# Rescheduling the two layer-norm statistics passes: smaller x load groups, first-pass statistics spread over seven ticks, second pass moved later

A Trainium2 kernel in raw Bass, reviewed for correctness before it was run.

## The reference

~~~python
import numpy as np
import jax
import jax.numpy as jnp
def _softmax(x, axis=-1):
    return jax.nn.softmax(x, axis=axis)
def _gelu(x):
    return jax.nn.gelu(x, approximate=True)
def _silu(x):
    return jax.nn.silu(x)
def _sigmoid(x):
    return jax.nn.sigmoid(x)
def _layernorm(x, axis=-1, eps=1e-05):
    m = jnp.mean(x, axis=axis, keepdims=True)
    v = jnp.var(x, axis=axis, keepdims=True)
    return (x - m) / jnp.sqrt(v + eps)
def _scatter_add(tgt, idx, src, axis=0):
    return tgt.at[idx].add(src)
def _segment_sum(src, seg, n):
    return jax.ops.segment_sum(src, seg, n)
kernel_name = 'mk_adj_preln_d2_adj_r2_09d77f'
def setup_inputs(seed: int=0):
    np.random.seed(seed)
    _w = jnp.asarray
    def _rec_inputs():
        import jax
        import jax.numpy as jnp
        _gk = jax.random.key(seed)
        x = -0.0002928 + 1 * jax.random.normal(jax.random.fold_in(_gk, 1), (32, 256, 128), jnp.float32)
        _a = jax.random.bernoulli(jax.random.fold_in(_gk, 2), 0.015625, (256, 256))
        _a = jnp.logical_or(_a, jnp.swapaxes(_a, -1, -2))
        _a = jnp.logical_or(_a, jnp.eye(256, dtype=bool))
        _af = _a.astype(jnp.float32)
        adj = _af
        return (x, adj)
    x, adj = _rec_inputs()
    def _L0_gnn_setup():
        import jax, jax.numpy as jnp
        import numpy as np
        ALPHA = 0.2
        key = jax.random.key(seed)
        k1, k2, k3, k4 = jax.random.split(key, 4)
        B, N, Fin, Fout = (8, 1024, 128, 128)
        h = jax.random.normal(k1, (B, N, Fin), dtype=jnp.float32)
        adj = jax.random.randint(k2, (N, N), 0, 2).astype(jnp.float32)
        adj = jnp.maximum(adj, jnp.eye(N, dtype=jnp.float32))
        def xavier(k, shape, gain=1.414):
            fan_in, fan_out = (shape[0], shape[1])
            a = gain * np.sqrt(6.0 / (fan_in + fan_out))
            return jax.random.uniform(k, shape, dtype=jnp.float32, minval=-a, maxval=a)
        W = xavier(k3, (Fin, Fout))
        a = xavier(k4, (2 * Fout, 1))
        return {'h': h, 'adj_matrix': adj, 'W': W, 'a': a}
    _L0_gnn_all = _L0_gnn_setup()
    _L0_gnn_in = {k: v for k, v in _L0_gnn_all.items() if k in ('W', 'a')}
    del _L0_gnn_all
    def _L1_gnn_setup():
        import jax, jax.numpy as jnp
        import numpy as np
        B, T, D, H = (64, 1024, 128, 128)
        MAX_SKIP = 4
        def _lstm_last(Wih, Whh, bih, bhh, xs):
            N, _, Hd = xs.shape
            bias = bih + bhh
            def step(carry, x_t):
                h, c = carry
                g = x_t @ Wih.T + h @ Whh.T + bias
                i, f, gg, o = jnp.split(g, 4, axis=-1)
                c = jax.nn.sigmoid(f) * c + jax.nn.sigmoid(i) * jnp.tanh(gg)
                h = jax.nn.sigmoid(o) * jnp.tanh(c)
                return ((h, c), None)
            init = (jnp.zeros((N, Hd), xs.dtype), jnp.zeros((N, Hd), xs.dtype))
            (h_last, _), _ = jax.lax.scan(step, init, jnp.swapaxes(xs, 0, 1))
            return h_last
        key = jax.random.key(seed)
        ks = jax.random.split(key, 8)
        s = 0.05
        x = jax.random.normal(ks[0], (B, T, D), jnp.float32)
        adj = jax.random.uniform(ks[1], (T, T), jnp.float32) / T
        Wg0 = jax.random.normal(ks[2], (D, H), jnp.float32) * s
        bg0 = jnp.zeros((H,), jnp.float32)
        Wg1 = jax.random.normal(ks[3], (H, H), jnp.float32) * s
        bg1 = jnp.zeros((H,), jnp.float32)
        Wih = jax.random.normal(ks[4], (MAX_SKIP, 4 * H, H), jnp.float32) * s
        Whh = jax.random.normal(ks[5], (MAX_SKIP, 4 * H, H), jnp.float32) * s
        bih = jax.random.normal(ks[6], (MAX_SKIP, 4 * H), jnp.float32) * s
        bhh = jax.random.normal(ks[7], (MAX_SKIP, 4 * H), jnp.float32) * s
        return dict(x=x, adj=adj, Wg0=Wg0, bg0=bg0, Wg1=Wg1, bg1=bg1, Wih=Wih, Whh=Whh, bih=bih, bhh=bhh)
    _L1_gnn_all = _L1_gnn_setup()
    _L1_gnn_in = {k: v for k, v in _L1_gnn_all.items() if k in ('Wg0', 'bg0', 'Wg1', 'bg1', 'Wih', 'Whh', 'bih', 'bhh')}
    del _L1_gnn_all
    return {'x': x, 'adj': adj, 'L0_gnn_W': _L0_gnn_in['W'], 'L0_gnn_a': _L0_gnn_in['a'], 'L1_gnn_Wg0': _L1_gnn_in['Wg0'], 'L1_gnn_bg0': _L1_gnn_in['bg0'], 'L1_gnn_Wg1': _L1_gnn_in['Wg1'], 'L1_gnn_bg1': _L1_gnn_in['bg1'], 'L1_gnn_Wih': _L1_gnn_in['Wih'], 'L1_gnn_Whh': _L1_gnn_in['Whh'], 'L1_gnn_bih': _L1_gnn_in['bih'], 'L1_gnn_bhh': _L1_gnn_in['bhh']}
def reference(x, adj, L0_gnn_W, L0_gnn_a, L1_gnn_Wg0, L1_gnn_bg0, L1_gnn_Wg1, L1_gnn_bg1, L1_gnn_Wih, L1_gnn_Whh, L1_gnn_bih, L1_gnn_bhh):
    import jax
    import jax.numpy as jnp
    def _L0_gnn_ref(h, adj_matrix, W, a):
        import jax, jax.numpy as jnp
        import numpy as np
        ALPHA = 0.2
        Fout = W.shape[1]
        Wh = jnp.einsum('bnf,fo->bno', h, W)
        a1, a2 = (a[:Fout, 0], a[Fout:, 0])
        s1 = Wh @ a1
        s2 = Wh @ a2
        e = s1[:, :, None] + s2[:, None, :]
        e = jnp.where(e >= 0, e, ALPHA * e)
        e = jnp.where(adj_matrix[None] == 0, -jnp.inf, e)
        attention = jax.nn.softmax(e, axis=-1)
        h_prime = jnp.einsum('bij,bjo->bio', attention, Wh)
        return h_prime
    def _L1_gnn_ref(x, adj, Wg0, bg0, Wg1, bg1, Wih, Whh, bih, bhh):
        import jax, jax.numpy as jnp
        import numpy as np
        B, T, D, H = (64, 1024, 128, 128)
        MAX_SKIP = 4
        def _lstm_last(Wih, Whh, bih, bhh, xs):
            N, _, Hd = xs.shape
            bias = bih + bhh
            def step(carry, x_t):
                h, c = carry
                g = x_t @ Wih.T + h @ Whh.T + bias
                i, f, gg, o = jnp.split(g, 4, axis=-1)
                c = jax.nn.sigmoid(f) * c + jax.nn.sigmoid(i) * jnp.tanh(gg)
                h = jax.nn.sigmoid(o) * jnp.tanh(c)
                return ((h, c), None)
            init = (jnp.zeros((N, Hd), xs.dtype), jnp.zeros((N, Hd), xs.dtype))
            (h_last, _), _ = jax.lax.scan(step, init, jnp.swapaxes(xs, 0, 1))
            return h_last
        h = jax.nn.relu(jnp.einsum('ts,bsh->bth', adj, x @ Wg0 + bg0))
        h = jax.nn.relu(jnp.einsum('ts,bsh->bth', adj, h @ Wg1 + bg1))
        Bv, Tv, Hd = h.shape
        for p in range(1, MAX_SKIP + 1):
            nw = Tv // p
            wins = h[:, :nw * p, :].reshape(Bv * nw, p, Hd)
            last = _lstm_last(Wih[p - 1], Whh[p - 1], bih[p - 1], bhh[p - 1], wins)
            idx = jnp.arange(nw) * p + (p - 1)
            h = h.at[:, idx, :].set(last.reshape(Bv, nw, Hd))
        return h
    h = jnp.maximum(_layernorm(x, axis=-1), 0.0)
    x = x + _L0_gnn_ref(h, adj, L0_gnn_W, L0_gnn_a)
    h = jnp.maximum(_layernorm(x, axis=-1), 0.0)
    x = x + _L1_gnn_ref(h, adj, L1_gnn_Wg0, L1_gnn_bg0, L1_gnn_Wg1, L1_gnn_bg1, L1_gnn_Wih, L1_gnn_Whh, L1_gnn_bih, L1_gnn_bhh)
    return x
_drawn_inputs = setup_inputs
def setup_inputs(seed=0):
    import zlib
    import numpy as np
    out = dict(_drawn_inputs(seed))
    spreads = {'L1_gnn_bg0': (0.0, 0.1), 'L1_gnn_bg1': (0.0, 0.289)}
    factors = {'L1_gnn_Whh': 8.0, 'L1_gnn_bih': 3.65, 'L1_gnn_bhh': 3.596}
    for name, (base, spread) in spreads.items():
        noise = np.random.default_rng([zlib.crc32(name.encode()), seed]).standard_normal(out[name].shape)
        drawn = base * np.exp(spread * noise) if base else spread * noise
        out[name] = jnp.asarray(drawn.astype(out[name].dtype))
    for name, factor in factors.items():
        out[name] = (out[name] * factor).astype(out[name].dtype)
    return out
~~~

## The kernel before

This version passed the check below.

Parts that the change does not touch are left out, as marked.

~~~python
import concourse.bass as bass
from concourse import mybir
from contextlib import ExitStack
def preln_gat_gcn_lstm_kernel(
    nc: bass.Bass,
    x: bass.AP,
    adj: bass.AP,
    adj_t: bass.AP,
    w_gat: bass.AP,
    w_gat_t: bass.AP,
    a_gat: bass.AP,
    w_gcn0: bass.AP,
    b_gcn0: bass.AP,
    w_gcn1: bass.AP,
    b_gcn1: bass.AP,
    w_ih_t: bass.AP,
    w_hh_t: bass.AP,
    b_ih_t: bass.AP,
    b_hh_t: bass.AP,
    out: bass.AP,
):
    fp32 = mybir.dt.float32
    fp32r = mybir.dt.float32r
    ALU = mybir.AluOpType
    ACT = mybir.ActivationFunctionType
    B, N, D = x.shape
    P = 128
    assert D == P and N == 2 * P
    TILES = B * N // P
    PAIRS = B // 2
    NODES = B * N
    QUARTER = TILES // 4
    X_GROUPS = [(0, 4), (4, 4), (8, 8)] + [(c * QUARTER, QUARTER) for c in range(1, 4)]
    FIRST = 3
    PN = 2 * N
    EPS = 1e-5
    SLOPE = 0.2
    SLOPE_RATIO = SLOPE / (1.0 - SLOPE)
    MASKED = -1e30
    SKIPS = 4
    GCN_LOADS = 8
    GATES = 4
    I, F, G, O = range(GATES)
    x_v = x.rearrange("b (u p) f -> p (b u) f", p=P)
    out_v = out.rearrange("b (u p) f -> p (b u) f", p=P)
    ctx = ExitStack()
    with ctx:
        def sb(name, shape, dt=fp32):
            return ctx.enter_context(nc.sbuf_tensor(name, shape, dt))
        def sem(name):
            return ctx.enter_context(nc.semaphore(name))
        xs = sb("xs", [P, TILES, D])
        with ExitStack() as first_skips:
            wl_of = [[first_skips.enter_context(nc.sbuf_tensor(f"wl_{part}0", [P, 2, 2, GATES * D], fp32r))]
                     for part in ("hi", "lo")]
        result0 = sb("result0", [P, 2, 8 * N])
        for part, name in zip(wl_of, ("hi", "lo")):
            part.append(sb(f"wl_{name}1", [P, 2, 2, GATES * D], fp32r))
        work = sb("work", [P, 8192])
        s_hi = sb("s_hi", [P, 4, 512], fp32r)
        s_lo = sb("s_lo", [P, 4, 512], fp32r)
        v_norm = sb("v_norm", [P, 4, D])
        with ExitStack() as raw:
            adj_raw = raw.enter_context(nc.sbuf_tensor("adj_raw", [P, 2, N], fp32))
            adjT_raw = raw.enter_context(nc.sbuf_tensor("adjT_raw", [P, 2, N], fp32))
# ... lines 66 to 88 left out
        bl = sb("bl", [P, SKIPS * GATES])
        stats = sb("stats", [P, 2, TILES, 6])
        shift = sb("shift", [P, 2, TILES])
        scale = sb("scale", [P, 2, TILES])
# ... lines 93 to 96 left out
        half = sb("half", [P, TILES])
        ln_v = sb("ln_v", [P, 4, QUARTER])
        m2 = sb("m2", [P, 4, 4])
        low = sb("low", [P, 4])
# ... lines 101 to 103 left out
        with ExitStack() as early:
            def sb_early(name, shape):
                return early.enter_context(nc.sbuf_tensor(name, shape, fp32))
# ... lines 107 to 113 left out
        with ExitStack() as parts_end:
            h_lo = parts_end.enter_context(nc.sbuf_tensor("h_lo", [P, NODES], fp32r))
# ... lines 116 to 118 left out
        R_C, R_TC, R_IG, R_H = 4, 5, 6, 7
        RUN = [0, 22, 43]
        RUNS = [22, 21, 21]
        def one_row(r):
            return lw[:, 1, r, :]
        ps = ctx.enter_context(nc.psum_tensor("ps", [P, 8, 512], fp32))
# ... lines 125 to 128 left out
        psA = ps[:, 6:8, 0:2 * (D + 2)]
        x_in = [sem(f"x_in{c}") for c in range(len(X_GROUPS))]
        gat_w_in = sem("gat_w_in")
        wext_in = sem("wext_in")
# ... lines 133 to 194 left out
        BESIDE = 4
        TURNED = 4 + F
# ... lines 197 to 213 left out
        ROUNDS = ([(2, 8 * i, 8 * i + 4) for i in range(B // 8)]
                  + [(3, (16 * i, u), (16 * i, u + 1)) for i in range(B // 16) for u in (0, 2)]
                  + [(4, 16 * i, 16 * i + 8) for i in range(B // 16)])
        LAST = 4
        END = len(ROUNDS) - 1
        WITHIN = PAIRS // 2
        SUMMED = [8, 9, 15]
        HALVED = [12, 13, 15, 14]
# ... lines 222 to 269 left out
        result_of = [result[:, i, :] for result in (result0, result1) for i in range(2)]
        def wl(part, p, m):
            return wl_of[part][(p - 1) // 2][:, (p - 1) % 2, m, :]
        block = ctx.enter_context(nc.Block())
        @block.sync
        def _(sp):
            for (lo, cnt), arrived in zip(X_GROUPS, x_in):
                sp.dma_start(xs[:, lo:lo + cnt, :], x_v[:, lo:lo + cnt, :]).then_inc(arrived, 16)
            sp.dma_start(wraw[:, 0], w_ih_t).then_inc(lstm_w_in, 16)
            sp.dma_start(wraw[:, 1], w_hh_t).then_inc(lstm_w_in, 16)
# ... lines 280 to 286 left out
            sp.dma_start(b1_col[:, :], b_gcn1.rearrange("(f o) -> f o", o=1)).then_inc(gcn_w_in, 16)
            def store(q, lo, hi):
                sp.wait_ge(*added(q))
                sp.dma_start(out_v[:, q * 4 + lo:q * 4 + hi, :], xs[:, q * 4 + lo:q * 4 + hi, :]).then_inc(stored, 16)
            for q in range(PAIRS - len(HALVED)):
                store(q, 0, 4)
            for q in HALVED:
                store(q, 0, 2)
            sp.wait_ge(stored, 16 * (PAIRS + len(HALVED)))
        @block.gpsimd
        def _(pool):
            n = 0
            def done(ins):
                nonlocal n
                n += 1
                ins.then_inc(pool_step, 1)
                pool.wait_ge(pool_step, n)
            done(nc.gpsimd.memset(ident[:, :], 0.0))
            nc.gpsimd.affine_select(out=ident[:, :], in_=ident[:, :], compare_op=ALU.not_equal, fill=1.0, base=0,
                                    pattern=[[-1, P]], channel_multiplier=1).then_inc(ident_ok, 1)
            done(nc.gpsimd.memset(b_raw[:, :], 0.0))
            nc.gpsimd.nop().then_inc(b_zero, 1)
            nc.gpsimd.memset(wh[:, :, :, D + 2:D + 3], 1.0)
            nc.gpsimd.memset(ones[:, :].bitcast(fp32), 1.0).then_inc(ones_ok, 1)
            done(nc.gpsimd.memset(half[:, :], -0.5))
            def norm_scale(which, lo, cnt):
                st = stats[:, which, lo:lo + cnt, :]
                me, qe, mo, qo = st[:, :, 1], st[:, :, 2], st[:, :, 4], st[:, :, 5]
                a, b, c, d = (v[:, 0:cnt] for v in (ln_a, ln_b, ln_c, ln_d))
                sc, sh = scale[:, which, lo:lo + cnt], shift[:, which, lo:lo + cnt]
                done(nc.gpsimd.tensor_tensor(b, me, mo, ALU.subtract))
                nc.gpsimd.tensor_tensor(a, qe, qo, ALU.add)
                done(nc.gpsimd.tensor_tensor(d, b, b, ALU.mult))
                nc.gpsimd.tensor_scalar(a, a, 1.0 / D, EPS, ALU.mult, ALU.add)
                done(nc.gpsimd.tensor_scalar(d, d, 0.25, 0.0, ALU.mult, ALU.add))
                nc.gpsimd.tensor_tensor(c, me, mo, ALU.add)
                done(nc.gpsimd.tensor_tensor(a, a, d, ALU.add))
                nc.gpsimd.tensor_scalar(c, c, -0.5, 0.0, ALU.mult, ALU.add)
                done(nc.gpsimd.tensor_tensor(sc, a, half[:, 0:cnt], ALU.pow))
                nc.gpsimd.tensor_tensor(sh, c, sc, ALU.mult).then_inc(ln_ok, cnt // 4)
                pool.wait_ge(ln_ok, which * PAIRS + (lo + cnt) // 4)
            for c, (lo, cnt) in enumerate(X_GROUPS):
                if c < FIRST:
                    pool.wait_ge(ln_var, 2 * c + 2)
                    sc, sh = scale[:, 0, lo:lo + cnt], shift[:, 0, lo:lo + cnt]
                    done(nc.gpsimd.tensor_tensor(sc, ln_v[:, 0, lo:lo + cnt], half[:, 0:cnt], ALU.pow))
                    nc.gpsimd.tensor_tensor(sh, ln_v[:, 2, lo:lo + cnt], sc, ALU.mult).then_inc(ln_ok, cnt // 4)
                else:
                    pool.wait_ge(stats_ok, lo + cnt)
                    norm_scale(0, lo, cnt)
                if c == FIRST - 1:
                    pool.wait_ge(adjT_in, 16)
                    done(nc.gpsimd.tensor_copy(adjT_hi[:, :, :], adjT_raw[:, :, :]))
                    nc.gpsimd.tensor_tensor(adjT_lo[:, :, :], adjT_raw[:, :, :], adjT_hi[:, :, :].bitcast(fp32),
                                            ALU.subtract).then_inc(adjT_ok, 1)
            pool.wait_ge(rs_read, 1)
            done(nc.gpsimd.tensor_copy(rs_full[:, :].bitcast(fp32r), rs_raw[:, :]))
            for b in range(2):
                done(nc.gpsimd.tensor_copy(rs_parts[0:64, b], rs_full[0:64]))
                done(nc.gpsimd.tensor_copy(rs_parts[96:P, b], rs_full[96:P]))
                done(nc.gpsimd.tensor_tensor(rs_parts[64:96, b], rs_raw[64:96], rs_full[64:96], ALU.subtract))
            nc.gpsimd.nop().then_inc(rs_ok, 1)
            pool.wait_ge(gcn_w_in, GCN_LOADS * 16)
            done(nc.gpsimd.tensor_copy(wg_hi[:, :, :], wg_raw[:, :, :]))
            nc.gpsimd.tensor_tensor(wg_lo[:, :, :], wg_raw[:, :, :], wg_hi[:, :, :].bitcast(fp32), ALU.subtract)
            nc.gpsimd.tensor_copy(ident_r[:, :], ident[:, :])
            nc.gpsimd.tensor_tensor(bl[:, :], bl_raw[:, 0], bl_raw[:, 1], ALU.add)
            done(nc.gpsimd.tensor_copy(b_full[:, :].bitcast(fp32r), b_raw[:, :]))
            done(nc.gpsimd.tensor_copy(b0_parts[0:32], b_full[0:32]))
            done(nc.gpsimd.tensor_tensor(b0_parts[32:64], b_raw[32:64], b_full[32:64], ALU.subtract))
            done(nc.gpsimd.tensor_copy(b0_parts[64:P], b_full[64:P]))
            nc.gpsimd.nop().then_inc(b_ok, 1)
            pool.wait_ge(adjT_ok, 1)
            pool.wait_ge(adj_neg_ok, 1)
            for part, placed in ((adjT_hi, adjP_hi), (adjT_lo, adjP_lo)):
                by_t = part[:, :, 0:252].rearrange("p u (a q j) -> p u j q a", q=3, j=4)
                for u in range(2):
                    to = placed[:, u].rearrange("p (j m) -> p j m", j=4)
                    for q in range(3):
                        nc.gpsimd.tensor_copy(to[:, :, RUN[q]:RUN[q] + 21], by_t[:, u, :, q, :].bitcast(fp32))
                ins = nc.gpsimd.tensor_copy(placed.rearrange("p u (j m) -> p u j m", j=4)[:, :, :, 21],
                                            part[:, :, 252:256].bitcast(fp32))
            done(ins)
            nc.gpsimd.nop().then_inc(adjP_ok, 1)
            def split_weights(p, m, c):
                i, j = (p - 1) // 2, (p - 1) % 2
                g = slice(c * 2 * D, (c + 1) * 2 * D)
                done(nc.gpsimd.tensor_copy(wl_of[0][i][:, j, m, g], wraw[:, m, p - 1, g]))
                done(nc.gpsimd.tensor_tensor(wl_of[1][i][:, j, m, g], wraw[:, m, p - 1, g],
                                             wl_of[0][i][:, j, m, g].bitcast(fp32), ALU.subtract))
            pool.wait_ge(lstm_w_in, 32)
            split_weights(1, 0, 0)
            split_weights(1, 0, 1)
            nc.gpsimd.nop().then_inc(wl_ok, 1)
            def second_scale(c):
                pool.wait_ge(stats_ok, TILES + (c + 1) * QUARTER)
                norm_scale(1, c * QUARTER, QUARTER)
            def second_norm(q):
                if q == 0:
                    pool.wait_ge(a_T, PAIRS)
                else:
                    pool.wait_ge(b_lo[0], q)
                for k in range(4):
                    i = q * 4 + k
                    ins = nc.gpsimd.tensor_scalar(v_norm[:, k, :], xs[:, i, :], scale[:, 1, i:i + 1], shift[:, 1, i:i + 1],
                                                  ALU.mult, ALU.add)
                ins.then_inc(b_v, 1)
            second_scale(0)
            second_scale(1)
            pieces = [(p, m, c) for p in range(2, SKIPS + 1) for m in range(2) for c in range(2)]
            for q in range(PAIRS):
                second_norm(q)
                if q in (4, 6):
                    second_scale(q // 2)
                for n_, piece in enumerate(pieces):
                    if 7 + 3 * n_ // 4 == q:
                        split_weights(*piece)
            nc.gpsimd.nop().then_inc(wl_ok, 1)
        @block.scalar
        def _(act):
            act.dma_start(wt[:, :], w_gat_t).then_inc(gat_w_in, 16)
            act.dma_start(a12[:, :], a_gat).then_inc(gat_w_in, 16)
            act.dma_start(wext[:, 1:D + 1], w_gat).then_inc(wext_in, 16)
            act.dma_start(adj_raw[:, :, :], adj.rearrange("(u p) n -> p u n", p=P)).then_inc(adj_in, 16)
            act.dma_start(adjT_raw[:, :, :], adj_t.rearrange("(u p) n -> p u n", p=P)).then_inc(adjT_in, 16)
            act.wait_ge(ident_ok, 1)
            nc.scalar.activation(warm[:, :], ident[:, 0:1], ACT.Relu)
            def normalise(which, q, which_tiles, s_v):
                for k in which_tiles:
                    i = q * 4 + k
                    ins = nc.scalar.activation(v_norm[:, k, :],
                                               xs[:, bass.ds(i, 1), :].rearrange("p o f -> p (o f)"), ACT.Relu,
                                               scale=scale[:, which, bass.ds(i, 1)],
                                               bias=shift[:, which, bass.ds(i, 1)])
                ins.then_inc(s_v, 1)
            def first_norm(t, ph, live):
                if live(0):
                    if isinstance(t, int):
                        act.wait_ge(ln_ok, t + 1 if t < 7 else PAIRS)
                    after(act, a_T, t, 0)
                    normalise(0, t, range(4), a_v)
            def early_a(t, ph, live):
                if live(1):
                    act.wait_ge(a_W, t)
                    after(act, a_att, t - 4, 0)
                    nc.scalar.activation(
                        wh[:, (ph - 1) % 4, :, 0:D + 2].rearrange("p (b u) f -> p b u f", b=2),
                        psW.rearrange("p b (u f) -> p b u f", u=2), ACT.Copy).then_inc(a_wh, 1)
                if live(0):
                    act.wait_ge(a_T, t + 1)
                    after(act, a_S, t, 0)
                    nc.scalar.activation(hT[:, :], psT, ACT.Relu).then_inc(a_hT, 1)
                if live(2):
                    m = (ph - 2) % 4
                    act.wait_ge(a_bias, t - 1)
                    after(act, a_PT, t - 5, 0)
                    for k in range(4):
# ... lines 444 to 452 left out
            def phase_a(t, ph, live):
# ... lines 454 to 456 left out
                late_a(*behind)
                if isinstance(t, int) and t == 4:
                    act.wait_ge(rs_ps, 1)
                    nc.scalar.activation(rs_raw[:, :], ps[:, 7, 0:N], ACT.Copy).then_inc(rs_read, 1)
            act.wait_ge(ones_ok, 1)
            def phase_b(t, ph, live):
# ... lines 463 to 465 left out
                if live(5):
                    for j, g in enumerate((I, G, O)):
                        act.wait_ge(one_gate, t * 3 + (j + 1 - 15))
                        if g == O:
# ... lines 470 to 472 left out
                def part_hi(s):
                    if not live(s):
                        return
                    if s == 4:
                        dst = h_hi[:, bass.ds((t - 4) * PN, PN)]
                    else:
                        dst = s_hi[:, s, :]
# ... lines 480 to 495 left out
            ticks(act, 5, 4, phase_a, beside=phase_b, lag=1)
            ticks(act, 6, 1, phase_b, first=BESIDE)
            act.wait_ge(wl_ok, 2)
            def cell_tanh(r, k, par):
# ... lines 500 to 503 left out
            def gate(r, k, par, g):
# ... lines 505 to 507 left out
                act.wait_ge(c_gate[par], gate_base[r] + before + j + 1)
                if k == 0 and g == O and r > 0:
                    act.wait_ge(c_h[par], h_base[r])
                nc.scalar.activation(lw[:, par, g, 0:cols], ps[:, 4 * par + g, 0:cols],
                                     ACT.Tanh if g == G else ACT.Sigmoid,
                                     bias=bl[:, (p - 1) * GATES + g:(p - 1) * GATES + g + 1]
                                     ).then_inc(c_act[par], 1)
            for r in range(len(ROUNDS)):
                p = steps_of(r)
                for g in (I, G, O):
# ... lines 518 to 521 left out
                else:
                    act.wait_ge(one_h, PAIRS)
                for g in (I, G, O):
                    gate(r, 0, 1, g)
                cell_tanh(r, 0, 1)
                for k in range(1, p):
                    for par in range(2):
                        for g in (I, G, F, O):
                            gate(r, k, par, g)
                        if (k, par) != (p - 1, 1):
                            cell_tanh(r, k, par)
            cell_tanh(len(ROUNDS) - 1, LAST - 1, 1)
            for n_, q in enumerate(SUMMED):
                act.wait_ge(e_sum, n_ + 1)
                nc.scalar.activation(xs[:, q * 4:q * 4 + 4, :].rearrange("p k f -> p (k f)"), ps[:, bank_out(q), :],
                                     ACT.Copy).then_inc(e_out, 1)
            for q in HALVED:
                act.wait_ge(*added(q))
                act.dma_start(out_v[:, q * 4 + 2:q * 4 + 4, :], xs[:, q * 4 + 2:q * 4 + 4, :]).then_inc(stored, 16)
        @block.vector
        def _(dve):
            def first_statistics(c, part=0):
                dve.wait_ge(x_in[c], 16)
                for k in range(min(8, X_GROUPS[c][1])):
                    i = X_GROUPS[c][0] + part * 8 + k
                    nc.vector.bn_stats(stats[:, 0, i, :], xs[:, i, :]).then_inc(stats_ok, 1)
            def first_variance(c):
                lo, cnt = X_GROUPS[c]
                st = stats[:, 0, lo:lo + cnt, :]
                me, qe, mo, qo = st[:, :, 1], st[:, :, 2], st[:, :, 4], st[:, :, 5]
                a, b, m, d = (ln_v[:, k, lo:lo + cnt] for k in range(4))
                dve.wait_ge(stats_ok, lo + cnt)
                nc.vector.tensor_tensor(b, me, mo, ALU.subtract).then_inc(ln_step, 1)
                nc.vector.tensor_tensor(a, qe, qo, ALU.add).then_inc(ln_step, 1)
                nc.vector.tensor_tensor(m, me, mo, ALU.add).then_inc(ln_step, 1)
                dve.wait_ge(ln_step, 5 * c + 1)
                nc.vector.scalar_tensor_tensor(d, b, 0.25, b, ALU.mult, ALU.mult).then_inc(ln_step, 1)
                dve.wait_ge(ln_step, 5 * c + 3)
                nc.vector.tensor_scalar(a, a, 1.0 / D, EPS, ALU.mult, ALU.add).then_inc(ln_step, 1)
                nc.vector.tensor_scalar(m, m, -0.5, None, ALU.mult).then_inc(ln_var, 1)
                dve.wait_ge(ln_step, 5 * c + 5)
                nc.vector.tensor_tensor(a, a, d, ALU.add).then_inc(ln_var, 1)
            for c in range(2):
                first_statistics(c)
                first_variance(c)
            dve.wait_ge(wa_ps, 1)
            nc.vector.tensor_scalar(wext[:, D + 1:D + 2], ps[:, 0, 0:1], -1.0, None, ALU.mult)
            nc.vector.tensor_scalar(wext[:, 0:1], ps[:, 0, 0:1], 1.0 - SLOPE, None, ALU.mult)
            nc.vector.tensor_copy(wa2[:, :], ps[:, 0, 1:2].to_broadcast([P, P])).then_inc(wa_ok, 1)
            first_statistics(2)
            first_variance(2)
            dve.wait_ge(adj_in, 16)
            nc.vector.tensor_scalar(adj_neg[:, :, :], adj_raw[:, :, :], 0.0, MASKED, ALU.is_equal, ALU.mult
                                    ).then_inc(adj_neg_ok, 1)
            def phase_a(t, ph, live):
                def statistics(k):
                    if live(5):
                        if k == 0:
                            dve.wait_ge(a_x1, (t - 5) * 2 + 2)
                        i = (t - 5) * 4 + k
                        nc.vector.bn_stats(stats[:, 1, bass.ds(i, 1), :].rearrange("p o s -> p (o s)"),
                                           xs[:, bass.ds(i, 1), :].rearrange("p o f -> p (o f)")
                                           ).then_inc(stats_ok, 1)
                for k in range(0):
                    statistics(k)
                def scores(k):
                    b, u, m = k // 2, k % 2, (ph - 1) % 4
                    return nc.vector.tensor_tensor_reduce(
                        out=score[:, m, k], in0=psS[:, b * N:(b + 1) * N], in1=adj_neg[:, u, :],
                        scale=SLOPE_RATIO, scalar=-3e38, op0=ALU.add, op1=ALU.max, accum_out=m2[:, m, k:k + 1])
                def row_maximum(k):
                    m = (ph - 2) % 4
                    if k == 0:
                        nc.vector.scalar_tensor_tensor(low[:, :], m2[:, m, :], -SLOPE / SLOPE_RATIO, wh[:, m, :, 0],
                                                       ALU.mult, ALU.add).then_inc(low_ok, 1)
                    elif k == 1:
                        dve.wait_ge(low_ok, t - 1)
                        nc.vector.scalar_tensor_tensor(ebias[:, m, :], m2[:, m, :], -1.0 / SLOPE_RATIO, low[:, :],
                                                       ALU.mult, ALU.min).then_inc(a_bias, 1)
                if isinstance(t, int) and t == 1:
                    dve.wait_ge(adj_neg_ok, 1)
                if live(1):
                    dve.wait_ge(a_S, t)
                for k in range(4):
                    if live(2):
                        row_maximum(k)
                    if live(1):
                        ins = scores(k)
                if live(1):
                    ins.then_inc(a_t, 1)
                for k in range(0, 2):
                    statistics(k)
                if live(1):
                    dve.wait_ge(a_wh, t)
                    dve.wait_ge(a_t, t)
                    for k in range(4):
                        m, b = (ph - 1) % 4, k // 2
                        ins = nc.vector.scalar_tensor_tensor(score[:, m, k], psS[:, b * N:(b + 1) * N],
                                                             wh[:, m, k, D + 1:D + 2], score[:, m, k], ALU.max, ALU.add)
                    ins.then_inc(a_z, 1)
                if live(4):
                    dve.wait_ge(a_att, t - 3)
                    pa = psA.rearrange("p b (u f) -> p b u f", u=2)
                    nc.vector.reciprocal(rinv[:, :].rearrange("p (b u) -> p b u", b=2),
                                         pa[:, :, :, D + 1]).then_inc(a_x1, 1)
                    for k in range(2, 4):
                        statistics(k)
                    dve.wait_ge(a_x1, (t - 4) * 2 + 1)
                    for k in range(4):
                        xt = xs[:, bass.ds((t - 4) * 4 + k, 1), :].rearrange("p o f -> p (o f)")
                        ins = nc.vector.scalar_tensor_tensor(xt, pa[:, k // 2, k % 2, 0:D], rinv[:, k:k + 1], xt,
                                                             ALU.mult, ALU.add)
                    ins.then_inc(a_x1, 1)
                else:
                    for k in range(2, 4):
                        statistics(k)
                if isinstance(t, int) and 1 <= t < 4:
                    for part in range(2):
                        first_statistics(FIRST + t - 1, part)
            def phase_b(t, ph, live):
                if live(6):
                    hi, lo = (h[:, bass.ds((t - 6) * PN, PN)] for h in (h_hi, h_lo))
                    dve.wait_ge(one_act, t * 4 - 20)
                    after(dve, one_lo, t - 6, 0)
                    o, tc = (one_row(n_).rearrange("p (b j m) -> p j b m", b=2, j=4) for n_ in (O, R_TC))
                    to = one_row(R_H).rearrange("p (j m) -> p j m", j=4)
                    for q in range(3):
                        run = slice(RUN[q], RUN[q] + RUNS[q])
                        run2 = slice(2 * RUN[q], 2 * (RUN[q] + RUNS[q]))
                        ins = nc.vector.tensor_tensor(to[:, :, run2].rearrange("p j (a b) -> p j b a", b=2),
                                                      o[:, :, :, run], tc[:, :, :, run], ALU.mult)
                    ins.then_inc(one_h, 1)
                    dve.wait_ge(one_h, t - 5)
                    nc.vector.tensor_copy(hi, one_row(R_H)).then_inc(one_hi, 1)
                if live(5):
                    dve.wait_ge(one_act, t * 4 - 18)
                    nc.vector.tensor_tensor(one_row(R_C), one_row(I), one_row(G), ALU.mult).then_inc(one_cell, 1)
                if live(6):
                    dve.wait_ge(one_hi, t - 5)
                    nc.vector.tensor_tensor(lo, one_row(R_H), hi.bitcast(fp32), ALU.subtract).then_inc(one_lo, 1)
                def part_lo(s):
                    if not live(s):
                        return
                    dve.wait_ge(b_hi[s], t - s + 1)
                    if s == 4:
                        hi = h_hi[:, bass.ds((t - 4) * PN, PN)]
                        dst = h_lo[:, bass.ds((t - 4) * PN, PN)]
                    else:
                        hi, dst = s_hi[:, s, :], s_lo[:, s, :]
                        after(dve, b_mm[s + 1], t - s, 0)
                    if s in (1, 3):
                        ins = nc.vector.tensor_tensor(dst, ps[:, TURNED if s == 3 else 0, :], hi.bitcast(fp32), ALU.subtract)
                    else:
                        ins = nc.vector.scalar_tensor_tensor(dst, ps[:, s - 1, :], 0.0, hi.bitcast(fp32), ALU.max,
                                                             ALU.subtract)
                    ins.then_inc(b_lo[s], 1)
                part_lo(4)
                part_lo(2)
                part_lo(3)
                if live(0):
                    v = v_norm[:, :, :].rearrange("p k f -> p (k f)")
                    dve.wait_ge(b_v, t + 1)
                    after(dve, b_mm[1], t, 0)
                    nc.vector.tensor_scalar(s_hi[:, 0, :], v, 0.0, None, ALU.max).then_inc(b_hi[0], 1)
                    dve.wait_ge(b_hi[0], t + 1)
                    nc.vector.scalar_tensor_tensor(s_lo[:, 0, :], v, 0.0, s_hi[:, 0, :].bitcast(fp32), ALU.max,
                                                   ALU.subtract).then_inc(b_lo[0], 1)
                part_lo(1)
            ticks(dve, 5, 4, phase_a, beside=phase_b)
            ticks(dve, 6, 1, phase_b, first=BESIDE)
            def row(r, par, n_):
                return lw[:, par, n_, 0:cols_of(r, par)]
            def acts(r, k, par, n_):
                dve.wait_ge(c_act[par], acts_before(r, k) + n_)
            def places(r, k, par):
                cols = cols_of(r, par)
                if k < steps_of(r) - 1:
                    return s_hi[:, par, 0:cols], s_lo[:, par, 0:cols], lambda v: v[:, 0:cols]
                return (window_cols(h_hi, r, par, k), window_cols(h_lo, r, par, k),
                        lambda v: like_window(v, r, par))
            def part_hi(r, k, par):
                hi, lo, shaped = places(r, k, par)
                acts(r, k, par, GATES if k == 0 else 5)
                nc.vector.tensor_tensor(hi, shaped(lw[:, par, O, :]), shaped(lw[:, par, R_TC, :]), ALU.mult
                                        ).then_inc(c_hi[par], 1)
            def full_h(r, k, par):
                nc.vector.tensor_tensor(row(r, par, R_H), row(r, par, O), row(r, par, R_TC), ALU.mult
                                        ).then_inc(c_h[par], 1)
            def part_lo(r, k, par):
                hi, lo, shaped = places(r, k, par)
                dve.wait_ge(c_hi[par], part_base[r] + k + 1)
                dve.wait_ge(c_h[par], h_base[r] + k + 1)
                nc.vector.tensor_tensor(lo, shaped(lw[:, par, R_H, :]), hi.bitcast(fp32), ALU.subtract
                                        ).then_inc(c_lo[par], 1)
            def to_result(r, par, k, ins_of):
# ... lines 717 to 722 left out
            def result_h(r, par):
                acts(r, LAST - 1, par, 5)
                o, tc = (like_window(lw[:, par, n_, :], r, par) for n_ in (O, R_TC))
                to_result(r, par, LAST - 1, lambda to, part: nc.vector.tensor_tensor(to, part(o), part(tc), ALU.mult)
                          ).then_inc(c_h[par], 1)
            def join(r, k, par):
                hi, lo = (window_cols(h, r, par, k).bitcast(fp32) for h in (h_hi, h_lo))
                to_result(r, par, k, lambda to, part: nc.vector.tensor_tensor(to, part(hi), part(lo), ALU.add))
            def cell(r, k, par):
                c, ig = row(r, par, R_C), row(r, par, R_IG)
# ... lines 733 to 746 left out
            def add_pair(q):
                dve.wait_ge(d_T, added(q)[1])
                xq = xs[:, q * 4:q * 4 + 4, :].rearrange("p k f -> p (k f)")
                nc.vector.tensor_tensor(xq, ps[:, bank_out(q), :], xq, ALU.add).then_inc(d_out, 1)
            for r in range(len(ROUNDS)):
                p = steps_of(r)
                q = steps_of(r - 1) if r > 0 else None
# ... lines 754 to 760 left out
                if q == LAST:
                    result_h(r - 1, 1)
                elif q:
                    part_hi(r - 1, q - 1, 1)
                    full_h(r - 1, q - 1, 1)
                part_lo(r, 0, 0)
                if q and q < LAST:
                    part_lo(r - 1, q - 1, 1)
                for k in range(p):
                    for par in range(2):
                        if (k, par) == (0, 0):
                            continue
                        cell(r, k, par)
                        if p == LAST and k > 0:
                            join(r, k - 1, par)
                        if r == END and (k, par) == (0, 1):
                            add_pair(1)
                        elif r == END and (k, par) != (LAST - 1, 1):
                            add_pair(2 * k + par + 1)
                        if (k, par) == (LAST - 1, 0):
                            result_h(r, par)
                        elif (k, par) != (p - 1, 1):
                            part_hi(r, k, par)
                            full_h(r, k, par)
# ... lines 785 to 792 left out
        def _(pe):
# ... lines 794 to 867 left out
            def phase_b(t, ph, live):
                if live(5):
                    if isinstance(t, int) and t == 5:
                        pe.wait_ge(a_pT, PAIRS)
                        pe.wait_ge(a_x1, 2 * PAIRS)
                        pe.wait_ge(wl_ok, 1)
                    if isinstance(t, int) and t == PAIRS + 4:
                        pe.wait_ge(wl_ok, 2)
                        for s in range(1, 4):
                            pe.wait_ge(b_lo[s], PAIRS)
                        pe.wait_ge(one_lo, 4)
                        for g in (I, G):
# ... lines 880 to 887 left out
                def turned():
                    if not live(3):
                        return
                    if isinstance(t, int) and t == 3:
                        pe.wait_ge(a_pT, PAIRS)
                    pe.wait_ge(b_y, t - 2)
                    after(pe, b_lo[3], t - 3, 0)
# ... lines 895 to 897 left out
                for s in (4, 3, 2, 1):
# ... lines 899 to 903 left out
                    if isinstance(t, int) and t == s:
                        pe.wait_ge((a_hT, a_wh, a_wh, a_z)[s - 1], PAIRS)
                    pe.wait_ge(b_lo[s - 1], t - s + 1)
                    hi, lo = parts(s - 1)
# ... lines 908 to 935 left out
            for r in range(len(ROUNDS)):
                p = steps_of(r)
                if r == 0:
                    pe.wait_ge(wl_ok, 2)
                    for s in range(1, 5):
                        pe.wait_ge(b_lo[s], PAIRS)
                if p == 2:
                    pe.wait_ge(one_lo, 4 * r + 4)
# ... lines 944 to 947 left out
                for k in range(p):
                    for par in range(2):
                        cols = cols_of(r, par)
                        gates = [I, G, O] if k == 0 else [I, G, F, O]
                        if r == 0 and k == 0 and par == 1:
                            pe.wait_ge(one_act, 4 * PAIRS - 1)
                        seen = [I, G, O] if k == 1 else [I, G, F, O]
                        a_n = acts_before(r, k) - 1
                        for g in gates:
                            if (r, k, par) == (0, 0, 0) and g in (I, G):
                                continue
                            if g in seen and (r, k) != (0, 0):
                                pe.wait_ge(c_act[par], a_n - (len(seen) - seen.index(g)) + 1)
                            if r == END and (k, g) == (1, F):
                                pe.wait_ge(d_out, par + 1)
# ... lines 963 to 1011 left out
def kernel(x, adj, L0_gnn_W, L0_gnn_a, L1_gnn_Wg0, L1_gnn_bg0, L1_gnn_Wg1, L1_gnn_bg1, L1_gnn_Wih, L1_gnn_Whh,
# ... lines 1013 to 1028 left out
    for name, a in ins.items():
        arrays[f"in_{name}"] = a
        args.append(nc.dram_tensor(f"in_{name}", a.shape, mybir.dt.from_np(a.dtype), kind="ExternalInput").ap())
    args.append(nc.dram_tensor("result", x.shape, mybir.dt.from_np(x.dtype), kind="ExternalOutput").ap())
# ... lines 1033 to 1036 left out
~~~

## The change

The first-layer statistics were done in three bursts of sixteen tiles on the Vector engine during ticks 1 to 3, which held up the attention pipeline as it filled. The change splits one x load group in two and spreads the remaining 48 tiles over ticks 1 to 7 by the `SHARES` table. The second-layer statistics start at tick 8 instead of tick 5, and the last three pairs go to the end of phase A and to the first two separate ticks of phase B. ScalarE now waits for each pair's scale individually, and GpSimd asks for the second-layer scales a little later.

~~~diff
--- before.py
+++ after.py
@@ -29,10 +29,12 @@
     TILES = B * N // P
     PAIRS = B // 2
     NODES = B * N
     QUARTER = TILES // 4
-    X_GROUPS = [(0, 4), (4, 4), (8, 8)] + [(c * QUARTER, QUARTER) for c in range(1, 4)]
+    X_GROUPS = [(0, 4), (4, 4), (8, 8), (16, 8), (24, 8), (32, QUARTER), (48, QUARTER)]
     FIRST = 3
+    SHARES = [8, 10, 10, 5, 5, 5, 5]
+    AGAIN = len(SHARES) + 1
     PN = 2 * N
     EPS = 1e-5
     SLOPE = 0.2
     SLOPE_RATIO = SLOPE / (1.0 - SLOPE)
@@ -391,14 +393,13 @@
                     ins = nc.gpsimd.tensor_scalar(v_norm[:, k, :], xs[:, i, :], scale[:, 1, i:i + 1], shift[:, 1, i:i + 1],
                                                   ALU.mult, ALU.add)
                 ins.then_inc(b_v, 1)
             second_scale(0)
-            second_scale(1)
             pieces = [(p, m, c) for p in range(2, SKIPS + 1) for m in range(2) for c in range(2)]
             for q in range(PAIRS):
                 second_norm(q)
-                if q in (4, 6):
-                    second_scale(q // 2)
+                if q in (0, 4, 6):
+                    second_scale(max(1, q // 2))
                 for n_, piece in enumerate(pieces):
                     if 7 + 3 * n_ // 4 == q:
                         split_weights(*piece)
             nc.gpsimd.nop().then_inc(wl_ok, 1)
@@ -420,10 +421,9 @@
                                                bias=shift[:, which, bass.ds(i, 1)])
                 ins.then_inc(s_v, 1)
             def first_norm(t, ph, live):
                 if live(0):
-                    if isinstance(t, int):
-                        act.wait_ge(ln_ok, t + 1 if t < 7 else PAIRS)
+                    act.wait_ge(ln_ok, t + 1)
                     after(act, a_T, t, 0)
                     normalise(0, t, range(4), a_v)
             def early_a(t, ph, live):
                 if live(1):
@@ -539,13 +539,24 @@
                 act.wait_ge(*added(q))
                 act.dma_start(out_v[:, q * 4 + 2:q * 4 + 4, :], xs[:, q * 4 + 2:q * 4 + 4, :]).then_inc(stored, 16)
         @block.vector
         def _(dve):
-            def first_statistics(c, part=0):
-                dve.wait_ge(x_in[c], 16)
-                for k in range(min(8, X_GROUPS[c][1])):
-                    i = X_GROUPS[c][0] + part * 8 + k
+            def first_statistics(tiles):
+                for i in tiles:
+                    for c, (lo, _) in enumerate(X_GROUPS):
+                        if lo == i:
+                            dve.wait_ge(x_in[c], 16)
                     nc.vector.bn_stats(stats[:, 0, i, :], xs[:, i, :]).then_inc(stats_ok, 1)
+            def group(c):
+                return range(X_GROUPS[c][0], X_GROUPS[c][0] + X_GROUPS[c][1])
+            def second_statistics(q, which_tiles):
+                if 0 in which_tiles:
+                    dve.wait_ge(a_x1, q * 2 + 2)
+                for k in which_tiles:
+                    i = q * 4 + k
+                    nc.vector.bn_stats(stats[:, 1, bass.ds(i, 1), :].rearrange("p o s -> p (o s)"),
+                                       xs[:, bass.ds(i, 1), :].rearrange("p o f -> p (o f)")
+                                       ).then_inc(stats_ok, 1)
             def first_variance(c):
                 lo, cnt = X_GROUPS[c]
                 st = stats[:, 0, lo:lo + cnt, :]
                 me, qe, mo, qo = st[:, :, 1], st[:, :, 2], st[:, :, 4], st[:, :, 5]
@@ -561,30 +572,27 @@
                 nc.vector.tensor_scalar(m, m, -0.5, None, ALU.mult).then_inc(ln_var, 1)
                 dve.wait_ge(ln_step, 5 * c + 5)
                 nc.vector.tensor_tensor(a, a, d, ALU.add).then_inc(ln_var, 1)
             for c in range(2):
-                first_statistics(c)
+                first_statistics(group(c))
                 first_variance(c)
             dve.wait_ge(wa_ps, 1)
             nc.vector.tensor_scalar(wext[:, D + 1:D + 2], ps[:, 0, 0:1], -1.0, None, ALU.mult)
             nc.vector.tensor_scalar(wext[:, 0:1], ps[:, 0, 0:1], 1.0 - SLOPE, None, ALU.mult)
             nc.vector.tensor_copy(wa2[:, :], ps[:, 0, 1:2].to_broadcast([P, P])).then_inc(wa_ok, 1)
-            first_statistics(2)
+            first_statistics(group(2))
             first_variance(2)
             dve.wait_ge(adj_in, 16)
             nc.vector.tensor_scalar(adj_neg[:, :, :], adj_raw[:, :, :], 0.0, MASKED, ALU.is_equal, ALU.mult
                                     ).then_inc(adj_neg_ok, 1)
             def phase_a(t, ph, live):
-                def statistics(k):
-                    if live(5):
-                        if k == 0:
-                            dve.wait_ge(a_x1, (t - 5) * 2 + 2)
-                        i = (t - 5) * 4 + k
-                        nc.vector.bn_stats(stats[:, 1, bass.ds(i, 1), :].rearrange("p o s -> p (o s)"),
-                                           xs[:, bass.ds(i, 1), :].rearrange("p o f -> p (o f)")
-                                           ).then_inc(stats_ok, 1)
-                for k in range(0):
-                    statistics(k)
+                def statistics(lo, hi):
+                    if isinstance(t, int) and t < AGAIN:
+                        if t > 0:
+                            done = X_GROUPS[FIRST][0] + sum(SHARES[:t - 1])
+                            first_statistics(range(done + lo, done + min(hi, SHARES[t - 1])))
+                    elif live(AGAIN):
+                        second_statistics(t - AGAIN, range(lo, min(hi, 4)))
                 def scores(k):
                     b, u, m = k // 2, k % 2, (ph - 1) % 4
                     return nc.vector.tensor_tensor_reduce(
                         out=score[:, m, k], in0=psS[:, b * N:(b + 1) * N], in1=adj_neg[:, u, :],
@@ -608,10 +616,9 @@
                     if live(1):
                         ins = scores(k)
                 if live(1):
                     ins.then_inc(a_t, 1)
-                for k in range(0, 2):
-                    statistics(k)
+                statistics(0, 2)
                 if live(1):
                     dve.wait_ge(a_wh, t)
                     dve.wait_ge(a_t, t)
                     for k in range(4):
@@ -623,22 +630,21 @@
                     dve.wait_ge(a_att, t - 3)
                     pa = psA.rearrange("p b (u f) -> p b u f", u=2)
                     nc.vector.reciprocal(rinv[:, :].rearrange("p (b u) -> p b u", b=2),
                                          pa[:, :, :, D + 1]).then_inc(a_x1, 1)
-                    for k in range(2, 4):
-                        statistics(k)
+                    statistics(2, 4)
                     dve.wait_ge(a_x1, (t - 4) * 2 + 1)
                     for k in range(4):
                         xt = xs[:, bass.ds((t - 4) * 4 + k, 1), :].rearrange("p o f -> p (o f)")
                         ins = nc.vector.scalar_tensor_tensor(xt, pa[:, k // 2, k % 2, 0:D], rinv[:, k:k + 1], xt,
                                                              ALU.mult, ALU.add)
                     ins.then_inc(a_x1, 1)
                 else:
-                    for k in range(2, 4):
-                        statistics(k)
-                if isinstance(t, int) and 1 <= t < 4:
-                    for part in range(2):
-                        first_statistics(FIRST + t - 1, part)
+                    statistics(2, 4)
+                if isinstance(t, int) and t < AGAIN:
+                    statistics(4, max(SHARES))
+                if isinstance(t, int) and t == PAIRS + 4:
+                    second_statistics(PAIRS - 3, range(4))
             def phase_b(t, ph, live):
                 if live(6):
                     hi, lo = (h[:, bass.ds((t - 6) * PN, PN)] for h in (h_hi, h_lo))
                     dve.wait_ge(one_act, t * 4 - 20)
@@ -686,8 +692,10 @@
                     dve.wait_ge(b_hi[0], t + 1)
                     nc.vector.scalar_tensor_tensor(s_lo[:, 0, :], v, 0.0, s_hi[:, 0, :].bitcast(fp32), ALU.max,
                                                    ALU.subtract).then_inc(b_lo[0], 1)
                 part_lo(1)
+                if isinstance(t, int) and t in (BESIDE, BESIDE + 1):
+                    second_statistics(PAIRS - 2 + t - BESIDE, range(4))
             ticks(dve, 5, 4, phase_a, beside=phase_b)
             ticks(dve, 6, 1, phase_b, first=BESIDE)
             def row(r, par, n_):
                 return lw[:, par, n_, 0:cols_of(r, par)]
~~~

## The check

The check is the build for the chip, then a run in the instruction-level simulator with its race detector on. The run must end, and the outputs must be finite and agree with the reference within bounds. The ways it can end:

A. it passes
B. a data race: two accesses to the same memory (SBUF, PSUM or DRAM) that nothing orders, a PSUM bank conflict among them
C. a semaphore race: a wait that different increments can meet, or an increment or clear that is not ordered with a wait and can change what the wait sees
D. deadlock or hang: instructions wait on each other for ever, whether the build finds the cycle, the simulator stops, or the run times out
E. NaN or inf turns up in an output or on the way
F. wrong values: finite, but they differ from the reference by more than the check allows
G. a read of memory that was never written or still holds another tile's data, or an access out of bounds
H. the build refuses the kernel: no space, an operand or instruction that the hardware rules do not allow, or a check of the builder such as low-precision accumulation
I. the chip stops the program with an error

## The review, before the run

Constants: B=32, TILES=64, PAIRS=16, QUARTER=16. The `ticks` helper is not shown. The old `t + 1 if t < 7 else PAIRS`, guarded by `isinstance(t, int)`, only covers ScalarE's loop if tick 7 is unrolled. That points to a loop over ticks 8 to 15 with 16 to 20 unrolled, and `AGAIN` = 8 fits it.

**Coverage of the first pass.** `SHARES` sums to 48, and 16 + 48 = 64. In each tick 1 to 7, the calls `statistics(0, 2)`, `statistics(2, 4)` and `statistics(4, max(SHARES))` take disjoint consecutive ranges. Every share is at least 5, so nothing is skipped. Both branches of `live(4)` make the middle call. Group starts 16, 24, 32 and 48 are each met once in order, so each `x_in[c]` wait precedes that group's first read. `x_in` is sized from `X_GROUPS`, and the loads wait on nothing.

**stats_ok and ln_ok.** `stats_ok` after ticks 1 to 7 is 24, 34, 44, 49, 54, 59, 64. GpSimd waits for 24, 32, 48 and 64, met in ticks 1, 2, 4 and 7. `ln_ok` then runs 1, 2, 4, 6, 8, 12, 16, matching `(lo + cnt) // 4`. ScalarE's `act.wait_ge(ln_ok, t + 1)` needs tick 1 for pair 4, tick 2 for pair 6, tick 4 for pair 8 and tick 7 for pair 12. DVE tick t waits on scores of pair t-1 at the latest, so no cycle arises. A wait on a loop value is already used in `act.wait_ge(a_T, t + 1)`.

**Second pass.** Ticks 8 to 20 do pairs 0 to 12, and tick 20 (`PAIRS + 4`) adds 13. Phase B ticks 4 and 5 do 14 and 15. Those ticks must be unrolled because stage 6 is not yet live. The order is ascending, so thresholds 80, 96, 112 and 128 mean complete quarters. The data wait `a_x1 >= q*2+2` is kept; at pair 15 it needs 32, reached in tick 19.

**GpSimd against DVE in phase B.** `second_scale(max(1, q // 2))` gives 1, 2, 3 at q = 0, 4, 6, before pairs 4, 8 and 12 use them.
- Scale 1 needs pair 7 (tick 15). Phase B's overlapped ticks fall at the end of phase A, so tick 1's wait on `b_v` >= 2 is met.
- Scale 2 needs pair 11 (tick 19). DVE first depends on it in phase B tick 5, through `b_v` >= 6.
- Scale 3 needs 128, reached at the end of phase B tick 5. That tick needs only `second_norm(5)`. `second_norm(6)` precedes the wait and needs `b_lo[0]` >= 6 from the same tick. Tick 7 is the first to need `second_norm(7)`. No cycle.

**Buffers.** `second_norm(0)` now runs before scale 1, but `v_norm` is still released by `pool.wait_ge(a_T, PAIRS)`, and xs of pair 0 is ordered by `stats_ok` >= 80. The `ln_a` to `ln_d` scratch is protected between calls by the `ln_ok` wait; counts of 8 fit. `ln_v` still serves only tiles 0 to 15. The late reads of xs precede any final add: `stats_ok` leads through GpSimd and `b_v` to later work. First statistics of a tile always precede its overwrite; tick 7 overwrites pair 3 only.

**PSUM, dtypes, numerics.** No bank, operand type or formula changes. Groups 3 and 4 use the same `norm_scale` code as before.

**Least trust.** GpSimd now reaches its `rs_read` wait, and hence `rs_ok`, `b_ok` and `adjP_ok`, only after DVE tick 7. If hidden TensorE code waited on one of these within the first seven phase A ticks, it would deadlock. Row sums with bias parts and the placed adjacency belong to the graph convolution, so those waits should sit in phase B. The visible `wl_ok` wait is there. The inferred loop start at 8 is the second such place.

Chances: A 88%, B 3%, C 1%, D 5%, E 0.5%, F 1%, G 0.5%, H 0.5%, I 0.5%.

Forecast: A.

## The result

The version passed the check.

## An earlier try

An earlier version of this change deadlocked:

~~~text
DeadlockException: Deadlock detected!
simulate(): machine quiescent with 14 timeline(s) still parked — deadlock:
  core 0 I-185: parked on SemWait { wait: SyncWait { sync_type: semaphore, id: 126, ant_name: Some("stats_ok"), wait_mode: sem_ge_imm, wait_value: Some(64), wait_reg: None }, receive_overhead_ns: 35 }
  core 0 I-187: parked on DeviceAcquire { device: Engine { engine: Pool, component: WAIT_STAGE }, role: OTHER, parts: DeviceParts { mask: 65535, mode: 0 } }
  core 0 I-188: parked on DeviceAcquire { device: Engine { engine: Pool, component: WAIT_STAGE }, role: OTHER, parts: DeviceParts { mask: 65535, mode: 0 } }
  core 0 I-190: parked on DeviceAcquire { device: Engine { engine: Pool, component: WAIT_STAGE }, role: OTHER, parts: DeviceParts { mask: 65535, mode: 0 } }
  core 0 I-191: parked on DeviceAcquire { device: Engine { engine: Pool, component: WAIT_STAGE }, role: OTHER, parts: DeviceParts { mask: 65535, mode: 0 } }
  core 0 I-193: parked on DeviceAcquire { device: Engine { engine: Pool, component: WAIT_STAGE }, role: OTHER, parts: DeviceParts { mask: 65535, mode: 0 } }
[cut]
~~~

From that version to this one:

~~~diff
--- before.py
+++ after.py
@@ -416,20 +416,19 @@
                 for k in which_tiles:
                     i = q * 4 + k
                     ins = nc.scalar.activation(v_norm[:, k, :],
                                                xs[:, bass.ds(i, 1), :].rearrange("p o f -> p (o f)"), ACT.Relu,
                                                scale=scale[:, which, bass.ds(i, 1)],
                                                bias=shift[:, which, bass.ds(i, 1)])
                 ins.then_inc(s_v, 1)
             def first_norm(t, ph, live):
                 if live(0):
-                    if isinstance(t, int):
-                        act.wait_ge(ln_ok, t + 1 if t < 7 else PAIRS)
+                    act.wait_ge(ln_ok, t + 1)
                     after(act, a_T, t, 0)
                     normalise(0, t, range(4), a_v)
             def early_a(t, ph, live):
                 if live(1):
                     act.wait_ge(a_W, t)
                     after(act, a_att, t - 4, 0)
                     nc.scalar.activation(
                         wh[:, (ph - 1) % 4, :, 0:D + 2].rearrange("p (b u) f -> p b u f", b=2),
                         psW.rearrange("p b (u f) -> p b u f", u=2), ACT.Copy).then_inc(a_wh, 1)
~~~

## Which parts matter

Each of these was run through the same check:

- the change without its part at lines 399 to 425 (from `if q in (4, 6):`) of the kernel before: deadlocked ("DeadlockException: Deadlock detected! / simulate(): machine quiescent with 14 timeline(s) still parked — deadlock: /   core 0 I-185: parked on SemWait { wait: SyncWait { sync_type: semaphore, id: 126, ant_name: Some("stats_ok"), wait_mode: sem_ge_imm, wait_value: Some(64), wait_reg: None }, receive_overhead_ns: 35 }")

## Why

**The wait that decides it.** The earlier try differs from this version only in `first_norm` on ScalarE. It kept `act.wait_ge(ln_ok, t + 1 if t < 7 else PAIRS)` under `isinstance(t, int)`, and it deadlocked. GpSimd was parked on `stats_ok` at 64, the first-pass wait of the last x group, where `lo + cnt` is 48 + 16.

**Where 64 is reached.** `SHARES` gives the Vector engine `stats_ok` totals of 24, 34, 44, 49, 54, 59 and 64 after ticks 1 to 7. In tick 7, `done` is 16 + 43 = 59. `statistics(0, 2)` takes tiles 59 and 60 and brings the count to 61. Only then come `dve.wait_ge(a_wh, t)` with t = 7 and `dve.wait_ge(a_att, t - 3)` with 4. Tiles 61 and 62 follow, and tile 63 comes last, from `statistics(4, max(SHARES))`.

**The cycle in the earlier try.**
- In its tick 7, ScalarE waits in `first_norm` for `ln_ok` at 16.
- GpSimd brings `ln_ok` to 16 only after `stats_ok` reaches 64.
- The Vector engine brings `stats_ok` to 64 only at the end of its tick 7, after a wait for the seventh `a_wh`.
- ScalarE publishes that `a_wh` in the `early_a` call with t = 7.

If `first_norm` of tick 7 stands ahead of that call, this closes the circle. The body that fixes that order is left out, and the printed part of the report shows only GpSimd. So `a_wh` is the likely return edge; another one, such as `a_att` by way of `late_a`, is not excluded.

**Why this version holds.** With `act.wait_ge(ln_ok, t + 1)`, tick 7 asks for 8. That value comes with `stats_ok` 32, in Vector tick 2. The four groups from tile 16 on are first needed at ScalarE ticks 4, 6, 8 and 12, and their statistics are complete in Vector ticks 1, 2, 4 and 7. From tick 4 on the wait is served by a Vector tick at least three earlier; ticks 0 to 3 are served by the work before the ticks. In the earlier try the distance for tick 7 was zero.

Dropping the `isinstance` guard is the other half. The old single wait for 16 covered the ticks where `t` is a loop value. If the threshold alone were lowered and the guard kept, those ticks would read `scale` and `shift` with no `ln_ok` wait of their own (not run).

**One counter, two passes.** `stats_ok` counts both statistics passes. `AGAIN` = 8 starts the second pass after all 64 first-pass increments, so 64 cannot be met by second-pass tiles. The order then stays ascending: pairs 0 to 12 in ticks 8 to 20, pair 13 at the end of tick 20, pairs 14 and 15 at the ends of phase B ticks 4 and 5. The waits at 80, 96, 112 and 128 therefore each mean complete quarters.

**The tail.** `second_scale(3)` needs 128, reached at the end of Vector phase B tick 5. Earlier in that tick stands `dve.wait_ge(b_v, t + 1)` with 6, which `second_norm(5)` supplies. On GpSimd the scale call stands after `second_norm(6)`, so the supplier comes first. Placed at q = 4, the same call would stand ahead of `second_norm(5)` while `stats_ok` was 124, and both engines would stop (not run).

**Not settled.** The run with lines 399 to 425 put back restores both the old GpSimd condition and the old ScalarE wait. It stops on the same wait at 64. It therefore says nothing about the `q in (0, 4, 6)` part alone, since the later missing `second_scale(1)` was never reached.

## On a chip

The pass gives correct order and values in the simulator; nothing shown says whether the spread statistics save time on a chip. The code does guard the Vector engine's re-read of its own `xs` update with `dve.wait_ge(a_x1, q * 2 + 2)`, which matters because the Trainium skill's "VectorE: DVE Perf Modes" page says the drain between two Vector instructions does not make a read after a write safe.

## The review in hindsight

The forecast of a pass was right. The step that decided it was the table "needs tick 1 for pair 4, tick 2 for pair 6, tick 4 for pair 8 and tick 7 for pair 12", set against the ticks in which ScalarE uses those pairs. The earlier try failed on exactly that comparison, with a need and a supply both in tick 7.

The sentence that closes the cycle check reaches the right conclusion but is thin: "DVE tick t waits on scores of pair t-1 at the latest, so no cycle arises." It counts pairs and does not name `dve.wait_ge(a_wh, t)`, whose value ScalarE publishes and which stands ahead of most of that tick's statistics. Naming it would have pointed to why the supply should come from an earlier tick, and to the replaced `PAIRS` wait as one that might not have stayed.

The inference that tick 7 is unrolled agrees with the earlier try stopping at 64. The first place named for least trust, the later `rs_read` wait, did no harm.

## What to carry to other kernels

When work is spread over more pipeline ticks, look for every wait elsewhere that asks for all of it at once, since such a wait may have been harmless only because the work used to finish early. For each consumer tick, write down the producer tick that supplies its count, and require it to be earlier whenever the producer, ahead of that supply, waits for something that the consumer issues only after its own wait. Here the same schedule deadlocked with a wait for the full count in tick 7 and passed with a wait per pair.
